# Reworking the hand-off of the transposed input chunk between TensorE, ScalarE and VectorE in the projection phase

A Trainium2 kernel in raw Bass, reviewed for correctness before it was run.

## The reference

~~~python
import numpy as np
import jax
import jax.numpy as jnp
def _softmax(x, axis=-1):
    return jax.nn.softmax(x, axis=axis)
def _gelu(x):
    return jax.nn.gelu(x, approximate=True)
def _silu(x):
    return jax.nn.silu(x)
def _sigmoid(x):
    return jax.nn.sigmoid(x)
def _layernorm(x, axis=-1, eps=1e-05):
    m = jnp.mean(x, axis=axis, keepdims=True)
    v = jnp.var(x, axis=axis, keepdims=True)
    return (x - m) / jnp.sqrt(v + eps)
def _scatter_add(tgt, idx, src, axis=0):
    return tgt.at[idx].add(src)
def _segment_sum(src, seg, n):
    return jax.ops.segment_sum(src, seg, n)
kernel_name = 'mk_seq_postln_d1_jaxref_r4_95c1f3'
def setup_inputs(seed: int=0):
    np.random.seed(seed)
    _w = jnp.asarray
    def _L0_attn_setup():
        import jax, jax.numpy as jnp
        import numpy as np
        HIDDEN = 256
        HEADS = 16
        HEAD = HIDDEN // HEADS
        def _ternary_weight(key, shape):
            g = jax.random.normal(key, shape, dtype=jnp.float32)
            return jnp.where(jnp.abs(g) < 0.6, 0.0, jnp.sign(g)).astype(jnp.float32)
        def _tlin(x, w, s, b):
            return jnp.einsum('bsh,oh->bso', x, w) * s + b
        key = jax.random.key(seed)
        ks = jax.random.split(key, 10)
        x = jax.random.normal(ks[0], (2, 512, HIDDEN), dtype=jnp.float32)
        d = {'x': x}
        names = ['q', 'k', 'v', 'o']
        for i, n in enumerate(names):
            d[f'w_{n}'] = _ternary_weight(ks[1 + i], (HIDDEN, HIDDEN))
            d[f's_{n}'] = jnp.float32(0.02)
            d[f'b_{n}'] = jax.random.normal(ks[5 + i], (HIDDEN,), dtype=jnp.float32) * 0.02
        return d
    _L0_attn_in = _L0_attn_setup()
    def _L0_ffn_setup():
        import jax, jax.numpy as jnp
        import numpy as np
        BLOCK = 16
        _GRID = jnp.array([0.0, 0.5, 1.0, 1.5, 2.0, 3.0, 4.0, 6.0], dtype=jnp.float32)
        _MID = jnp.array([0.25, 0.75, 1.25, 1.75, 2.5, 3.5, 5.0], dtype=jnp.float32)
        def fp4_quant_dequant(x):
            shape = x.shape
            xb = x.reshape(shape[:-1] + (shape[-1] // BLOCK, BLOCK))
            scale = jnp.max(jnp.abs(xb), axis=-1, keepdims=True) / 6.0
            scale = jnp.maximum(scale, jnp.float32(1e-12))
            xn = xb / scale
            idx = jnp.searchsorted(_MID, jnp.abs(xn))
            q = _GRID[idx] * jnp.sign(xn) * scale
            return q.reshape(shape)
        def fp4_linear(x, w):
            xq = fp4_quant_dequant(x)
            wq = fp4_quant_dequant(w)
            return jnp.einsum('bsk,nk->bsn', xq, wq)
        key = jax.random.key(seed)
        k1, k2, k3, k4 = jax.random.split(key, 4)
        H, I = (256, 704)
        x = jax.random.normal(k1, (4, 1024, H), dtype=jnp.float32)
        w_gate = jax.random.normal(k2, (I, H), dtype=jnp.float32) * 0.02
        w_up = jax.random.normal(k3, (I, H), dtype=jnp.float32) * 0.02
        w_down = jax.random.normal(k4, (H, I), dtype=jnp.float32) * 0.02
        return {'x': x, 'w_gate': w_gate, 'w_up': w_up, 'w_down': w_down}
    _L0_ffn_in = _L0_ffn_setup()
    _d = {'L0_attn_x': _L0_attn_in['x'], 'L0_attn_w_q': _L0_attn_in['w_q'], 'L0_attn_s_q': _L0_attn_in['s_q'], 'L0_attn_b_q': _L0_attn_in['b_q'], 'L0_attn_w_k': _L0_attn_in['w_k'], 'L0_attn_s_k': _L0_attn_in['s_k'], 'L0_attn_b_k': _L0_attn_in['b_k'], 'L0_attn_w_v': _L0_attn_in['w_v'], 'L0_attn_s_v': _L0_attn_in['s_v'], 'L0_attn_b_v': _L0_attn_in['b_v'], 'L0_attn_w_o': _L0_attn_in['w_o'], 'L0_attn_s_o': _L0_attn_in['s_o'], 'L0_attn_b_o': _L0_attn_in['b_o'], 'L0_ffn_w_gate': _L0_ffn_in['w_gate'], 'L0_ffn_w_up': _L0_ffn_in['w_up'], 'L0_ffn_w_down': _L0_ffn_in['w_down']}
    _x0 = _d['L0_attn_x']
    _d['L0_attn_x'] = jax.random.normal(jax.random.fold_in(jax.random.key(seed), 1), (8, 1024, 256), dtype=_x0.dtype)
    del _x0
    return _d
def reference(L0_attn_x, L0_attn_w_q, L0_attn_s_q, L0_attn_b_q, L0_attn_w_k, L0_attn_s_k, L0_attn_b_k, L0_attn_w_v, L0_attn_s_v, L0_attn_b_v, L0_attn_w_o, L0_attn_s_o, L0_attn_b_o, L0_ffn_w_gate, L0_ffn_w_up, L0_ffn_w_down):
    def _L0_attn_ref(x, w_q, s_q, b_q, w_k, s_k, b_k, w_v, s_v, b_v, w_o, s_o, b_o):
        import jax, jax.numpy as jnp
        import numpy as np
        HIDDEN = 256
        HEADS = 16
        HEAD = HIDDEN // HEADS
        def _ternary_weight(key, shape):
            g = jax.random.normal(key, shape, dtype=jnp.float32)
            return jnp.where(jnp.abs(g) < 0.6, 0.0, jnp.sign(g)).astype(jnp.float32)
        def _tlin(x, w, s, b):
            return jnp.einsum('bsh,oh->bso', x, w) * s + b
        B, S, H = x.shape
        def split_heads(t):
            return t.reshape(B, S, HEADS, HEAD).transpose(0, 2, 1, 3)
        q = split_heads(_tlin(x, w_q, s_q, b_q))
        k = split_heads(_tlin(x, w_k, s_k, b_k))
        v = split_heads(_tlin(x, w_v, s_v, b_v))
        scores = jnp.einsum('bhqd,bhkd->bhqk', q, k) / jnp.sqrt(jnp.float32(HEAD))
        attn = jax.nn.softmax(scores, axis=-1)
        ctx = jnp.einsum('bhqk,bhkd->bhqd', attn, v)
        ctx = ctx.transpose(0, 2, 1, 3).reshape(B, S, H)
        return _tlin(ctx, w_o, s_o, b_o)
    def _L0_ffn_ref(x, w_gate, w_up, w_down):
        import jax, jax.numpy as jnp
        import numpy as np
        BLOCK = 16
        _GRID = jnp.array([0.0, 0.5, 1.0, 1.5, 2.0, 3.0, 4.0, 6.0], dtype=jnp.float32)
        _MID = jnp.array([0.25, 0.75, 1.25, 1.75, 2.5, 3.5, 5.0], dtype=jnp.float32)
        def fp4_quant_dequant(x):
            shape = x.shape
            xb = x.reshape(shape[:-1] + (shape[-1] // BLOCK, BLOCK))
            scale = jnp.max(jnp.abs(xb), axis=-1, keepdims=True) / 6.0
            scale = jnp.maximum(scale, jnp.float32(1e-12))
            xn = xb / scale
            idx = jnp.searchsorted(_MID, jnp.abs(xn))
            q = _GRID[idx] * jnp.sign(xn) * scale
            return q.reshape(shape)
        def fp4_linear(x, w):
            xq = fp4_quant_dequant(x)
            wq = fp4_quant_dequant(w)
            return jnp.einsum('bsk,nk->bsn', xq, wq)
        gate = fp4_linear(x, w_gate)
        y = fp4_linear(x, w_up)
        h = jax.nn.silu(gate) * y
        return fp4_linear(h, w_down)
    x = L0_attn_x
    x = _layernorm(x + _L0_attn_ref(x, L0_attn_w_q, L0_attn_s_q, L0_attn_b_q, L0_attn_w_k, L0_attn_s_k, L0_attn_b_k, L0_attn_w_v, L0_attn_s_v, L0_attn_b_v, L0_attn_w_o, L0_attn_s_o, L0_attn_b_o), axis=-1)
    x = _layernorm(x + _L0_ffn_ref(x, L0_ffn_w_gate, L0_ffn_w_up, L0_ffn_w_down), axis=-1)
    return x
_drawn_inputs = setup_inputs
def setup_inputs(seed=0):
    import zlib
    import numpy as np
    out = dict(_drawn_inputs(seed))
    spreads = {}
    factors = {'L0_attn_w_q': 8.0,
     'L0_attn_b_q': 8.0,
     'L0_attn_w_k': 8.0,
     'L0_attn_b_k': 8.0,
     'L0_attn_w_v': 8.0,
     'L0_attn_b_v': 8.0,
     'L0_attn_w_o': 8.0,
     'L0_attn_b_o': 2.899}
    for name, (base, spread) in spreads.items():
        noise = np.random.default_rng([zlib.crc32(name.encode()), seed]).standard_normal(out[name].shape)
        drawn = base * np.exp(spread * noise) if base else spread * noise
        out[name] = jnp.asarray(drawn.astype(out[name].dtype))
    for name, factor in factors.items():
        out[name] = (out[name] * factor).astype(out[name].dtype)
    return out
~~~

## The kernel before

This version failed with a data race:

~~~text
PsumBankConflict: PSUM bank conflict (core 0): DVE READ(ps) and the earlier Activation READ(ps) both use PSUM bank 0, partitions 0-31, and nothing orders them: the earlier instruction is Activation instruction #4 and engine DVE is only synchronized with Activation instructions through #3. Two engines may not access one 2048-byte PSUM bank within the same 32-partition quadrant at the same time, reads included and whether or not their bytes overlap (here partitions 0-127 on Activation and 0-127 on DVE): the bank is one single-ported RAM per partition and the hardware does not arbitrate. On trn2 the NEFF runs to completion and NRT reports TRAINIUM_NC_ERROR_TYPE_PSUM_COLLISION (NRT_EXEC_COMPLETED_WITH_ERR, code 1004), a colliding read can return corrupted data and a colliding Activation or DVE write is mostly dropped; measured for every pairing of a PE write, an Activation read or write and a DVE read or write in one block, clean across quadrants and across banks. Order the two with a semaphore wait, or put them on different banks. (neuron-cc's scheduler fences such pairs, in a pass concourse does not run; Tile serializes the accesses to each PSUM bank.)
Prior Instruction I-19000 : ACT Activation out=[dt.float32@xT_set:[[2048, 128], [1, 1024]]] in=[dt.float32@ps_set:[[4096, 128], [1, 1024]], 0, 1, 0] func=ActivationFunctionType.Copy  update:S[xT_ready]++1
[cut]
~~~

Parts that the change does not touch are left out, as marked.

~~~python
import itertools
import math
from contextlib import ExitStack
from dataclasses import dataclass
from typing import Callable
import concourse.bass as bass
from concourse import mybir
F32 = mybir.dt.float32
F32R = mybir.dt.float32r
BF16 = mybir.dt.bfloat16
ALU = mybir.AluOpType
ACT = mybir.ActivationFunctionType
AX = mybir.AxisListType
P = 128
BANK = 512
NB, S, H = 8, 1024, 256
T = NB * S
NH, D = 16, 16
I = 704
BLK = 16
HC = H // P
GH = 4
NG = NH // GH
AV = 32
GP = GH // 2
HALF = P // 2
PARTS_Q = (0, 0, 1)
PARTS_K = (0, 1, 0)
SLOTS = len(PARTS_Q)
DV = D + 1
NTILES = T // P
KR = SLOTS * D
KM = KR + 2
SCORE_ORDER = (1, 3, 0, 2)
RING = 3
PR = 3
PAIRS = 3
LOADS = 16 * 4 * SLOTS
NGR = NB * NG
QH = S // BANK
SB = 16
MU = GH * (S // P)
AHEAD = 4
LEAD = 2 * AHEAD
ARRIVED = 64
EPS = 1e-5
STEP = 2.0 ** 22
BEND = (STEP / 6.0) ** 0.5
FLAT = STEP * 4.0 / 3.0
NUDGE = 1.0 - 2.0 ** -22
PRODUCTS = ((0, 0), (0, 1), (1, 0))
MIDS = ((0.25, 0.5), (0.75, 0.5), (1.25, 0.5), (1.75, 0.5), (2.5, 1.0), (3.5, 1.0), (5.0, 2.0))
# ... lines 53 to 74 left out
def steps(eng, first, lo, hi, last, unroll):
# ... lines 76 to 81 left out
    for k in range(hi, last):
        yield At(None, k, unroll)
def wait(eng, sem, n):
    if isinstance(n, int):
        if n > 0:
# ... lines 87 to 104 left out
class MaximaOut:
# ... lines 106 to 109 left out
    def split(self, nc, dve, bank, i, done):
        dve.wait_ge(self.psum, i.lin(1, 1))
        wait(dve, self.arrived, i.lin(ARRIVED))
        nc.vector.tensor_copy(self.mrow[:, 0], bank[0:MU, 0:P]).then_inc(self.chain, 1)
        dve.wait_ge(self.chain, i.lin(1, 1))
# ... lines 115 to 124 left out
def build(nc, x, w_q, s_q, b_q, w_k, s_k, b_k, w_v, s_v, b_v, w_o, s_o, b_o, w_gate, w_up, w_down, out):
    x_tok = x.rearrange("b s h -> (b s) h")
    out_tok = out.rearrange("b s h -> (b s) h")
    qk_dram = nc.dram_tensor("qk_parts", [2, 2, NB, H, S], F32, kind="Internal").ap()
    ctx_dram = nc.dram_tensor("ctx_raw", [NG, P, T], F32, kind="Internal").ap()
    rden_dram = nc.dram_tensor("rden", [NH, T], F32, kind="Internal").ap()
    with ExitStack() as ctx:
        sb = lambda name, shape, dt=F32: ctx.enter_context(nc.sbuf_tensor(name, shape, dt))
        sem = lambda name: ctx.enter_context(nc.semaphore(name))
        local = lambda inner: lambda name, shape, dt=F32: inner.enter_context(nc.sbuf_tensor(name, shape, dt))
        ps = ctx.enter_context(nc.psum_tensor("ps", [P, 8, BANK], F32))
# ... lines 136 to 153 left out
        rden_ready = sem("rden_ready")
        rden_stored = sem("rden_stored")
        c_in = [sem(f"c_in{j}") for j in range(PAIRS)]
        x_in = [sem(f"x3_in{j}") for j in range(PAIRS)]
        weights_in = [sem(f"weights_in{j}") for j in range(4)]
        qk_consts_in = sem("qk_consts_in")
        vo_consts_in = sem("vo_consts_in")
        ffn_w_in = [sem(f"ffn_w_in{j}") for j in range(3)]
        first_maxima = sem("first_maxima")
        qk_float = sem("qk_float")
        v_ready = sem("v_ready")
        wt_ready = sem("wt_ready")
        wt_split = sem("wt_split")
        scales_done = sem("scales_done")
        with ExitStack() as inner:
            sbi = local(inner)
            vals = sbi("vals", [P, NTILES, NH, DV])
            first = project(nc, sbi, sem, x_tok, (w_q, w_k, w_v, w_o), (s_q, s_k, s_v, s_o), (b_q, b_k, b_v, b_o),
                            (w_gate, w_up, w_down), amax_w, rcp_w, scales_done, qk_dram, vals, ps, ident, wT, s_all, b_col, b_row, numbers, weights_in, qk_consts_in,
                            vo_consts_in, qs, ks, stack_in, negmax, maxima_out, qk_stored, first_maxima, qk_float,
                            v_ready)
        cin = sb("cin", [P, PAIRS, 2, HC, 2 * P])
        xin = sb("xin3", [P, PAIRS, 2, H])
        wguT = sb("wguT", [P, 2, HC, 2 * I], F32R)
        wdT = sb("wdT", [P, (I + P - 1) // P, H])
        buffers = feed_buffers(sb)
        room = sb("room", [P, PR * GH * BANK])
        with ExitStack() as inner:
            second = attend(nc, local(inner), sem, room, qk_dram, vals, ctx_dram, rden_dram, ps, ident,
                            (w_gate, w_up, w_down), amax_w, rcp_w, scales_done, ffn_w_in, wguT, wdT, qs, ks, stack_in, negmax, maxima_out,
                            qk_stored, first_maxima, qk_float, v_ready, wt_ready, wt_split, craw, sums, craw_stored,
                            rden_ready, rden_stored, x_tok, cin, xin, c_in, x_in)
        third = feed(nc, sb, sem, room, buffers, x_tok, ctx_dram, rden_dram, out_tok, ps, ident, wT, s_all, b_row,
                     wguT, wdT, wt_ready, wt_split, numbers, sums, craw_stored, rden_ready, rden_stored, cin, xin,
                     c_in, x_in)
        with nc.Block() as block:
            @block.sync
            def _(sp):
                first.sync(sp)
                second.sync(sp)
                third.sync(sp)
            @block.gpsimd
            def _(pool):
                first.gpsimd(pool)
                second.gpsimd(pool)
                third.gpsimd(pool)
            @block.tensor
            def _(pe):
                first.tensor(pe)
                second.tensor(pe)
                third.tensor(pe)
            @block.scalar
            def _(act):
                first.scalar(act)
                second.scalar(act)
                third.scalar(act)
            @block.vector
            def _(dve):
                first.vector(dve)
                second.vector(dve)
                third.vector(dve)
def project(nc, sb, sem, x_tok, ws, ss, bs, ffn_ws, amax_w, rcp_w, scales_done, qk_dram, vals, ps, ident, wT, s_all, b_col, b_row, numbers, weights_in,
            qk_consts_in, vo_consts_in, qs, ks, stack_in, negmax, maxima_out, qk_stored, first_maxima, qk_float, v_ready):
    C = BANK
    NCH = T // C
    TJ = C // P
    MAX_FROM = S // C + 2
    MAX_PER = 4
    TURN = MAX_FROM + MU // MAX_PER
    LAST = NTILES - S // P
    MX, QK, VV = 2, 4, 6
    w_nat = (vals[:, LAST:].rearrange("p t h d -> p (t h d)")[:, 0:4 * HC * H]
             .rearrange("p (m c h) -> p m c h", m=4, c=HC))
    xh = qs[:, 2].rearrange("p j n -> p (j n)").rearrange("p (s c n) -> p s c n", s=2, c=HC)
    wqk = sb("wqk", [P, 2, 2, HC, H], F32R)
    xin = sb("xin", [P, 2, TJ, H])
    xT = sb("xT", [P, 2, HC, C])
    xl = sb("xl", [P, 2, HC, C], F32R)
    qf = sb("qf", [P, 2, C])
    parts = sb("parts", [P, 2, 4, 2, C], F32R)
    stage = sb("stage", [P, 8 * H])
    stage_in = sem("stage_in")
    halfmax = sb("halfmax", [P, 2, 2, MU])
    ident_zero = sem("ident_zero")
    ident_ready = sem("ident_ready")
    numbers_ready = sem("numbers_ready")
    v_ones = sem("v_ones")
    wT_psum = sem("wT_psum")
    wT_ready = sem("wT_ready")
    w_split = sem("w_split")
    x_in = [sem(f"x_in{j}") for j in range(2)]
    xT_psum = sem("xT_psum")
    xT_ready = sem("xT_ready")
    xh_ready = sem("xh_ready")
    x_split = sem("x_split")
    qk_psum = sem("qk_psum")
    qk_split = sem("qk_split")
    ones_ready = sem("ones_ready")
    v_psum = sem("v_psum")
    max_psum = sem("max_psum0")
    max_read = sem("max_read0")
    max_whole = sem("max_whole0")
    def units(i):
        if i.k < MAX_FROM:
            return []
        first = (i.k - MAX_FROM) * MAX_PER
        return range(first, min(first + MAX_PER, MU + LEAD))
    def unit_at(u):
        group, n = divmod(u, MU)
        return group, n // (2 * GP), (n // 2) % GP, n % 2
    def scale_job(i):
        return {MAX_FROM - 2: 0, MAX_FROM - 1: 1, NCH - 2: 2}.get(i.k)
    def staged(job):
        if job == 2:
            return stage[:, 0:HC * I]
        return stage[0:I // 8, :]
    def chunks():
        return (At(None, k, 2) for k in range(NCH))
    def load_chunk(eng, i):
        eng.dma_start(xin[:, i.slot(2)], x_tok[bass.ds(i.lin(C), C), :].rearrange("(j p) h -> p j h", p=P)
                      ).then_inc(x_in[i.slot(2)], 16)
    def sync(sp):
        def load_weights(m):
            sp.dma_start(w_nat[:, m], ws[m].rearrange("(c p) i -> p c i", p=P)).then_inc(weights_in[m], 16)
        load_weights(0)
        load_chunk(sp, At(None, 0, 2))
        load_weights(1)
        load_weights(2)
        load_chunk(sp, At(None, 1, 2))
        load_weights(3)
        def first_groups(i):
            group = {MAX_FROM - 2: 0, MAX_FROM: 1}.get(i.k)
            if group is not None:
                sp.wait_ge(ones_ready, 2)
                for n in range(S // C):
                    sp.wait_ge(qk_stored[n], 64)
                load_stacks(sp, At(None, group, RING), qk_dram, qs, ks, stack_in)
        def stage_weights(job):
            if job is None:
                return
            wait(sp, scales_done, 3 * job)
            src = (ffn_ws[2].rearrange("(c p) i -> p c i", p=P) if job == 2
                   else ffn_ws[job].rearrange("(j p) h -> p j h", p=I // 8))
            dst = staged(job).rearrange("p (c i) -> p c i", c=src.shape[1])
            sp.dma_start(dst, src).then_inc(stage_in, 16)
        for i in chunks():
            stage_weights(scale_job(i))
            if i.k == TURN:
                maxima_out.into_stack(sp, qs, At(None, 0, RING), first_maxima, 1)
            for m in range(4):
                sp.wait_ge(qk_split, i.lin(4, m + 1))
                half = qk_dram[m // 2].rearrange("t b (c p) n -> b c p t n", p=P)
                half = half[bass.ds(i.turn(2, 1), 1), m % 2, :, :, i.slot(2) * C:(i.slot(2) + 1) * C]
                sp.dma_start(half.rearrange("b p t n -> (b p) t n"),
                             parts[:, i.slot(2), m].bitcast(F32)).then_inc(qk_stored[i.slot(2)], 16)
            first_groups(i)
    def gpsimd(pool):
        nc.gpsimd.memset(ident[:, :], 0.0).then_inc(ident_zero, 1)
        pool.wait_ge(ident_zero, 1)
        nc.gpsimd.affine_select(out=ident[:, :], in_=ident[:, :], compare_op=ALU.not_equal, fill=1.0, base=0,
                                pattern=[[-1, P]], channel_multiplier=1).then_inc(ident_ready, 1)
        for m in range(2):
            pool.dma_start(s_all[:, m:m + 1], ss[m].partition_broadcast(P)).then_inc(qk_consts_in, 16)
            pool.dma_start(b_col[:, m], bs[m].rearrange("(c p) -> p c", p=P),
                           allow_slow_non_contiguous=True).then_inc(qk_consts_in, 16)
        for m in range(2, 4):
            pool.dma_start(s_all[:, m:m + 1], ss[m].partition_broadcast(P)).then_inc(vo_consts_in, 16)
            pool.dma_start(b_row[:, m - 2], bs[m].partition_broadcast(P)).then_inc(vo_consts_in, 16)
        pool.wait_ge(ident_ready, 1)
        nc.gpsimd.memset(vals[:, 0:LAST, :, D:DV], 1.0).then_inc(v_ones, 1)
        for n, value in enumerate((EPS, -0.5, 1e-12, FLAT)):
            nc.gpsimd.memset(numbers[:, n:n + 1], value).then_inc(numbers_ready, 1)
        pool.wait_ge(v_ones, 1)
        pool.wait_ge(numbers_ready, 4)
        for half in range(2):
            top = half * HALF
            nc.gpsimd.memset(ks[top + P // 4:top + HALF, :, :, :].bitcast(F32), 1.0).then_inc(ones_ready, 1)
        pool.wait_ge(ones_ready, 2)
        pool.wait_ge(wT_psum, 4)
        nc.gpsimd.memset(vals[:, LAST:, :, D:DV], 1.0).then_inc(v_ones, 1)
    def tensor(pe):
        def weights_by_input(m):
            pe.wait_ge(weights_in[m], 16)
            for c in range(HC):
                for o in range(HC):
                    last = nc.tensor.transpose(ps[:, 2 + m, c * H + o * P:c * H + (o + 1) * P],
                                               w_nat[:, m, o, c * P:(c + 1) * P], ident[:, :])
            last.then_inc(wT_psum, 1)
        def transpose_x(i):
            pe.wait_ge(x_in[i.slot(2)], i.turn(2, 16, 16))
            wait(pe, x_split, i.lin(1))
            for c in range(HC):
                for j in range(TJ):
                    last = nc.tensor.transpose(ps[:, c, j * P:(j + 1) * P],
                                               xin[:, i.slot(2), j, c * P:(c + 1) * P], ident[:, :])
            last.then_inc(xT_psum, 1)
        pe.wait_ge(ident_ready, 1)
        weights_by_input(0)
        transpose_x(At(None, 0, 2))
        for m in range(1, 4):
            weights_by_input(m)
        pe.wait_ge(wT_ready, 4)
        pe.wait_ge(w_split, 2)
        def max_unit(i, k):
            if k >= len(units(i)):
                return
            u = units(i)[k]
            group, t, pair, bank = unit_at(u)
            if u % MU == 0:
                pe.wait_ge(stack_in[group], LOADS)
            if group == 1:
                pe.wait_ge(first_maxima, 1)
            wait(pe, max_read, u)
            for half in range(2):
                rows = slice(half * HALF, half * HALF + KR)
                last = nc.tensor.matmul(ps[:, MX + half, :], qs[rows, group, pair, t * P:(t + 1) * P],
                                        ks[rows, group, pair, bank * BANK:(bank + 1) * BANK],
                                        start=True, stop=True)
            last.then_inc(max_psum, 1)
        def queries_and_keys(i, m):
            wait(pe, qk_float, i.lin(4, m - 1))
            wait(pe, qk_split, i.lin(4, m - 1))
            for n, (a, b) in enumerate(PRODUCTS):
                if m == 0:
                    pe.wait_ge(x_split if b else xh_ready, i.lin(1, 1))
                x_half = xl if b else xh
                for c in range(HC):
                    last = nc.tensor.matmul(ps[:, QK + m % 2, :], wqk[:, a, m // 2, c, (m % 2) * P:(m % 2 + 1) * P],
                                            x_half[:, i.slot(2), c, :], start=n == 0 and c == 0,
                                            stop=n == len(PRODUCTS) - 1 and c == HC - 1)
            last.then_inc(qk_psum, 1)
        def values(i, j):
            if j % 2 == 0:
                wait(pe, v_ready, i.lin(2, j // 2 - 1))
            for c in range(HC):
                last = nc.tensor.matmul(ps[:, VV + j // 2, (j % 2) * H:(j % 2 + 1) * H],
                                        xT[:, i.slot(2), c, j * P:(j + 1) * P], wT[:, 0, c, :],
                                        start=c == 0, stop=c == HC - 1)
            if j % 2 == 1:
                last.then_inc(v_psum, 1)
        for i in chunks():
            if i.plus(1).ok(NCH):
                transpose_x(i.plus(1))
            if i.k == TURN:
                pe.wait_ge(max_whole, 1)
                maxima_out.transpose(nc, ps[:, MX], negmax, ident, At(None, 0, RING))
            pe.wait_ge(xT_ready, i.lin(1, 1))
            queries_and_keys(i, 0)
            max_unit(i, 0)
            queries_and_keys(i, 1)
            queries_and_keys(i, 2)
            max_unit(i, 1)
            queries_and_keys(i, 3)
            values(i, 0)
            max_unit(i, 2)
            values(i, 1)
            values(i, 2)
            max_unit(i, 3)
            values(i, 3)
    def scalar(act):
        def copy_xT(i):
            act.wait_ge(xT_psum, i.lin(1, 1))
            if i.plus(2).ok(NCH):
                load_chunk(act, i.plus(2))
            wait(act, v_psum, i.lin(2, -2))
            nc.scalar.activation(xh[:, i.slot(2)], ps[:, 0:2, :], ACT.Copy).then_inc(xh_ready, 1)
            nc.scalar.activation(xT[:, i.slot(2)], ps[:, 0:2, :], ACT.Copy).then_inc(xT_ready, 1)
        def copy_weights(m):
            act.wait_ge(wT_psum, m + 1)
            dst = wqk[:, 0, m] if m < 2 else wT[:, m - 2]
            nc.scalar.activation(dst, ps[:, 2 + m, :].rearrange("p (c o) -> p c o", c=HC),
                                 ACT.Copy).then_inc(wT_ready, 1)
        copy_weights(0)
        copy_xT(At(None, 0, 2))
        for m in range(1, 4):
            copy_weights(m)
        act.wait_ge(qk_consts_in, 64)
        for i in chunks():
            if i.plus(1).ok(NCH):
                copy_xT(i.plus(1))
            wait(act, qk_stored[i.slot(2)], i.turn(2, 64))
            for m in range(4):
                act.wait_ge(qk_psum, i.lin(4, m + 1))
                wait(act, qk_split, i.lin(4, m - 1))
                nc.scalar.activation(qf[:, m % 2], ps[:, QK + m % 2, :], ACT.Identity,
                                     bias=b_col[:, m // 2, m % 2:m % 2 + 1],
                                     scale=s_all[:, m // 2:m // 2 + 1])
                nc.scalar.activation(parts[:, i.slot(2), m, 0], ps[:, QK + m % 2, :], ACT.Identity,
                                     bias=b_col[:, m // 2, m % 2:m % 2 + 1],
                                     scale=s_all[:, m // 2:m // 2 + 1]).then_inc(qk_float, 1)
    def vector(dve):
        def take_max(i, k):
            if k < len(units(i)):
                u = units(i)[k]
                group, t, pair, bank = unit_at(u)
                dve.wait_ge(max_psum, u + 1)
                both = halfmax[:, group, bank].rearrange("p (a n) -> p a n", a=2)
                nc.vector.tensor_reduce(both[:, :, pair * (S // P) + t:pair * (S // P) + t + 1], ps[:, MX:MX + 2, :],
                                        AX.X, ALU.max, negate=True).then_inc(max_read, 1)
        def whole_max(group, tiles, done):
            whole, first, second = (a.rearrange("p (h t) -> p h t", t=S // P)[:, :, 0:tiles]
                                    for a in (negmax[:, group], halfmax[:, group, 0], halfmax[:, group, 1]))
            dve.wait_ge(max_read, done)
            nc.vector.tensor_tensor(whole, first, second, ALU.min).then_inc(max_whole, 1)
        def split_x(i):
            dve.wait_ge(xh_ready, i.lin(1, 1))
            nc.vector.tensor_tensor(xl[:, i.slot(2)], ps[:, 0:2, :], xh[:, i.slot(2)].bitcast(F32),
                                    ALU.subtract).then_inc(x_split, 1)
        def split_weights(m):
            dve.wait_ge(wT_ready, m + 1)
            nc.vector.tensor_tensor(wqk[:, 1, m], ps[:, 2 + m, :].rearrange("p (c o) -> p c o", c=HC),
                                    wqk[:, 0, m].bitcast(F32), ALU.subtract).then_inc(w_split, 1)
        def split_qk(i, m):
            p = parts[:, i.slot(2), m]
            dve.wait_ge(qk_float, i.lin(4, m + 1))
            nc.vector.tensor_tensor(p[:, 1], qf[:, m % 2], p[:, 0].bitcast(F32),
                                    ALU.subtract).then_inc(qk_split, 1)
        def weight_scales(job):
            if job is None:
                return
            w = staged(job).rearrange("p (n e) -> p n e", e=BLK)
            np_, nb = w.shape[0], w.shape[1]
            dve.wait_ge(stage_in, 16 * (job + 1))
            nc.vector.tensor_reduce(amax_w[0:np_, job, 0:nb], w, AX.X, ALU.max,
                                    apply_absolute_value=True).then_inc(scales_done, 1)
            dve.wait_ge(scales_done, 3 * job + 1)
            nc.vector.tensor_scalar(amax_w[0:np_, job, 0:nb], amax_w[0:np_, job, 0:nb], 1.0 / 6.0, 1e-12,
                                    ALU.mult, ALU.max).then_inc(scales_done, 1)
            dve.wait_ge(scales_done, 3 * job + 2)
            nc.vector.reciprocal(rcp_w[0:np_, job, 0:nb], amax_w[0:np_, job, 0:nb]).then_inc(scales_done, 1)
        def values(i, n):
            dve.wait_ge(v_psum, i.lin(2, n + 1))
            for j in (2 * n, 2 * n + 1):
                last = nc.vector.scalar_tensor_tensor(
                    out=vals[:, i.k * TJ + j, :, 0:D],
                    in0=ps[:, VV + n, (j % 2) * H:(j % 2 + 1) * H].rearrange("p (h d) -> p h d", d=D),
                    scalar=s_all[:, 2:3], in1=b_row[:, 0].rearrange("p (h d) -> p h d", d=D),
                    op0=ALU.mult, op1=ALU.add)
            last.then_inc(v_ready, 1)
        split_weights(0)
        split_x(At(None, 0, 2))
        split_weights(1)
        dve.wait_ge(vo_consts_in, 64)
        dve.wait_ge(wT_psum, 4)
        for i in chunks():
            if i.plus(1).ok(NCH):
                split_x(i.plus(1))
            if i.k == TURN:
                whole_max(0, S // P, MU)
                maxima_out.split(nc, dve, ps[:, MX], At(None, 0, RING), first_maxima)
            split_qk(i, 0)
            take_max(i, 0)
            split_qk(i, 1)
            split_qk(i, 2)
            take_max(i, 1)
            split_qk(i, 3)
            take_max(i, 2)
            values(i, 0)
            take_max(i, 3)
            values(i, 1)
            weight_scales(scale_job(i))
        whole_max(1, LEAD // GH, MU + LEAD)
    return Programs(sync, gpsimd, tensor, scalar, vector)
def ffn_weight_jobs(wgu, wd):
    np_ = wgu.shape[0]
    return [(wgu[:, 0].rearrange("p j (n e) -> p (j n) e", e=BLK), np_, 8 * H // BLK),
            (wgu[:, 1].rearrange("p j (n e) -> p (j n) e", e=BLK), np_, 8 * H // BLK),
            (wd[:, :, :].rearrange("p c (n e) -> p (c n) e", e=BLK), P, HC * I // BLK)]
def invert_sums(nc, dve, i, sums, craw_stored, rden_ready):
    for qh in range(QH):
        dve.wait_ge(craw_stored[qh], i.lin(32, 32))
    nc.vector.reciprocal(sums[:, :, :], sums[:, :, :]).then_inc(rden_ready, 1)
def store_rden(sp, i, rden_dram, sums, rden_ready, rden_stored):
    sp.wait_ge(rden_ready, i.lin(1, 1))
    n = i.lin(1)
    for qh in range(QH):
        dst = rden_dram[bass.ds((n % NG) * GH, GH), bass.ds((n // NG) * S + qh * BANK, BANK)]
        sp.dma_start(dst.rearrange("h (s n) -> h s n", s=SB), sums[:, qh]).then_inc(rden_stored, 16)
def load_context(sp, i, ctx_dram, rden_dram, cin, c_in):
    n = (i.k // 2) % PAIRS
    raw = ctx_dram.rearrange("(c g) (h a) t -> c (g h) a t", c=HC, a=AV)[:, :, 0:D, :]
    rden = rden_dram.rearrange("(c h) t -> c h t", c=HC)
    for c in range(HC):
        sp.dma_start(cin[:, n, 0, c], raw[c, :, :, bass.ds(i.lin(P), 2 * P)]).then_inc(c_in[n], 16)
        sp.dma_start(cin[:, n, 1, c], rden[c, :, bass.ds(i.lin(P), 2 * P)].unsqueeze(1)
                     .to_broadcast([NH // HC, D, 2 * P])).then_inc(c_in[n], 16)
def load_x(sp, i, x_tok, xin, x_in):
    n = (i.k // 2) % PAIRS
    sp.dma_start(xin[:, n], x_tok[bass.ds(i.lin(P), 2 * P), :].rearrange("(j p) h -> p j h", p=P)
                 ).then_inc(x_in[n], 16)
def load_stacks(eng, i, qk_dram, qs, ks, stack_in):
    n = i.slot(RING)
    for side, stack, order in ((0, qs, PARTS_Q), (1, ks, PARTS_K)):
        groups = qk_dram[side].rearrange("t b (g j a d) n -> t (b g) a d j n", d=D, a=2, j=GP)
        for j, part in enumerate(order):
            for half in range(2):
                src = groups[part, bass.ds(i.lin(1), 1), half].rearrange("x d j n -> (x d) j n")
                at = half * HALF + j * D
                eng.dma_start(stack[at:at + D, n].bitcast(F32), src).then_inc(stack_in[n], 16)
def attend(nc, sb, sem, room, qk_dram, vals, ctx_dram, rden_dram, ps, ident, ffn_ws, amax_w, rcp_w,
           scales_done, ffn_w_in, wguT, wdT, qs, ks, stack_in, negmax, maxima_out, qk_stored, first_maxima, qk_float, v_ready, wt_ready, wt_split, craw, sums,
           craw_stored, rden_ready, rden_stored, x_tok, cin, xin, c_in, x_in):
    KT = S // P
    ST = QH * KT
    SRING = 3
    MX, SC, PV = 0, 4, 7
    IC = (I + P - 1) // P
    WB = I // 8
    FQ_STEPS = 6 * (2 * len(MIDS) + 5)
    prob = room[:, :].rearrange("p (r h n) -> p r h n", r=PR, h=GH)
    wgu = sb("wgu", [WB, 2, 8, H])
    wd = sb("wd", [P, HC, I])
    fq = [sb(f"fq{j}", [P, 4 * H]) for j in range(3)]
    max_psum = sem("max_psum")
    max_read = sem("max_read")
    score_psum = sem("score_psum")
    prob_ready = sem("prob_ready")
    pv_done = sem("pv_done")
    craw_ready = sem("craw_ready")
    fq_chain = sem("fq_chain")
    wt_psum = sem("wt_psum")
    def projections_done(eng):
        for j in range(2):
            eng.wait_ge(qk_stored[j], 64 * (T // BANK // 2))
        eng.wait_ge(v_ready, 2 * (T // BANK))
    def alone(i):
        return i.k == NGR - 1
    def score_bank(i, n):
        return n % PV if alone(i) else SC + (i.k * ST * GH + n) % SRING
    def prob_slot(i, s):
        return (i.k * ST + s) % PR
    def scores_due(i, n):
        return max(n - (PV - 1), 0) if alone(i) else n - (SRING - 1)
    def items():
        for g in range(1, NGR):
            for u in range(LEAD if g == 1 else 0, MU):
                yield g, u
                if u == 0 and g > 1:
                    yield g - 1, None
        yield NGR - 1, None
    item = {which: n for n, which in enumerate(items())}
    def groups():
        return (At(None, k, RING) for k in range(-1, NGR))
    def maxima(i, s):
        if s < ST - AHEAD:
            return i.plus(1), 2 * (s + AHEAD)
        return i.plus(2), 2 * (s - (ST - AHEAD))
    def sync(sp):
        projections_done(sp)
        for j in range(2):
            sp.dma_start(wgu[:, j], ffn_ws[j].rearrange("(j p) h -> p j h", p=WB)).then_inc(ffn_w_in[j], 16)
        sp.dma_start(wd[:, :, :], ffn_ws[2].rearrange("(c p) i -> p c i", p=P)).then_inc(ffn_w_in[2], 16)
        def store(i, qh):
            sp.wait_ge(craw_ready, i.lin(QH, qh + 1))
            n = i.lin(1)
            sp.dma_start(ctx_dram[bass.ds(n % NG, 1), :, bass.ds((n // NG) * S + qh * BANK, BANK)]
                         .rearrange("a p n -> (a p) n"), craw[:, qh]).then_inc(craw_stored[qh], 16)
            if qh == 0:
                wait(sp, rden_stored, i.lin(16 * QH))
            sp.dma_start(sums[:, qh], craw[D:P:AV, qh, :].rearrange("h (s n) -> h s n", s=SB)
                         ).then_inc(craw_stored[qh], 16)
        for i in groups():
            if i.ok(NGR - 2):
                wait(sp, pv_done, i.lin(ST))
                load_stacks(sp, i.plus(2), qk_dram, qs, ks, stack_in)
            if i.plus(-1).ok(NGR):
                store_rden(sp, i.plus(-1), rden_dram, sums, rden_ready, rden_stored)
            if i.ok(NGR):
                store(i, 0)
            if i.ok(NGR - 1):
                maxima_out.into_stack(sp, qs, i.plus(1), max_read, item[i.k + 1, None] + 1)
            if i.k == NGR - 1:
                for qh in range(QH):
                    sp.wait_ge(craw_stored[qh], 32 * (NGR - 1))
                sp.wait_ge(rden_stored, 16 * QH * (NGR - 1))
                sp.wait_ge(pv_done, ST * (NGR - NG))
                for n in range(0, 2 * (PAIRS - 1), 2):
                    load_context(sp, At(None, n, 2), ctx_dram, rden_dram, cin, c_in)
                    load_x(sp, At(None, n, 2), x_tok, xin, x_in)
            if i.ok(NGR):
                store(i, 1)
    def tensor(pe):
        def max_due(i, u):
            if u == 0:
                pe.wait_ge(stack_in[i.slot(RING)], i.turn(RING, LOADS, LOADS))
            wait(pe, max_read, item[i.k, u] - 1)
        def max_bank(i, u, bank):
            half, pair, t = max_tile_at(u)
            rows = slice(half * HALF, half * HALF + KR)
            return nc.tensor.matmul(ps[:, MX + 2 * (item[i.k, u] % 2) + bank, :],
                                    qs[rows, i.slot(RING), pair, t * P:(t + 1) * P],
                                    ks[rows, i.slot(RING), pair, bank * BANK:(bank + 1) * BANK],
                                    start=True, stop=True)
        def transpose_max(i):
            wait(pe, max_read, max(item[i.k, None] - 1, item[i.k, MU - 1] + 1))
            maxima_out.transpose(nc, ps[:, MX + 2 * (item[i.k, None] % 2)], negmax, ident, i)
        def score_tile(i, s, n):
            slot = i.slot(RING)
            if s == 0 and n == 0:
                pe.wait_ge(maxima_out.arrived, i.lin(ARRIVED, ARRIVED))
            wait(pe, prob_ready, i.lin(ST * GH, scores_due(i, s * GH + n)))
            qh, kt = divmod(s, KT)
            pair, half = divmod(SCORE_ORDER[n], 2)
# ... lines 657 to 671 left out
        def values(i, s, half):
            qh, kt = divmod(s, KT)
            cols = slice(half * BANK // 2, (half + 1) * BANK // 2)
            if half == 0:
                pe.wait_ge(prob_ready, i.lin(ST * GH, (s + 1) * GH))
                if kt == 0:
                    wait(pe, craw_ready, i.lin(QH, qh))
            for h in range(GH):
                last = nc.tensor.matmul(ps[h * AV:h * AV + DV, PV, cols],
# ... lines 681 to 724 left out
    def scalar(act):
        def exps(i, s, tiles):
            wait(act, pv_done, i.lin(ST, s - (PR - 1)))
            for n in tiles:
                act.wait_ge(score_psum, i.lin(ST * GH, s * GH + n + 1))
# ... lines 730 to 732 left out
        def copy_values(i, qh):
            act.wait_ge(pv_done, i.lin(ST, (qh + 1) * KT))
            wait(act, craw_stored[qh], i.lin(32))
            nc.scalar.activation(craw[:, qh], ps[:, PV, :], ACT.Copy).then_inc(craw_ready, 1)
        for i in groups():
# ... lines 738 to 819 left out
def feed_buffers(sb):
    IC = (I + P - 1) // P
    NBX, NBH = H // BLK, I // BLK
# ... lines 823 to 840 left out
def feed(nc, sb, sem, room, buffers, x_tok, ctx_dram, rden_dram, out_tok, ps, ident, wT, s_all, b_row, wguT, wdT,
         wt_ready, wt_split, numbers, sums, craw_stored, rden_ready, rden_stored, cin, xin, c_in, x_in):
    NT = T // P
    IC = (I + P - 1) // P
    DN, WO, HT, GU, XT = 0, 1, 2, 4, 7
    U = 6
    NBX, NBH = H // BLK, I // BLK
# ... lines 848 to 869 left out
    def due(eng, name, n):
        wait(eng, sems[name], min(n, NT) if isinstance(n, int) else n)
    def each(eng):
        return (At(None, k, U) for k in range(NT + 7))
# ... lines 874 to 947 left out
    def scalar(act):
# ... lines 949 to 953 left out
        def output(t):
            due(act, "rstd2_ready", t.lin(1, 1))
            shift(t, 1, "shift2_chain")
            wait(act, stored[t.slot(2)], t.turn(2, 16))
            nc.scalar.activation(fin[:, t.slot(2)], z[:, t.slot(2)], ACT.Identity, bias=centre[:, 1, 1:2],
                                 scale=rstd[:, 1, 1:2]).then_inc(sems["fin_ready"], 1)
# ... lines 960 to 1106 left out
    def gpsimd(pool):
# ... lines 1108 to 1113 left out
        for i in each(pool):
# ... lines 1115 to 1141 left out
            if t.ok(NT):
# ... lines 1143 to 1145 left out
                due(pool, "hgrid_ready", t.lin(1, 1))
                wait(pool, sems["hT_psum"], t.lin(2))
                nc.gpsimd.tensor_tensor(hq[:, :].rearrange("p (n e) -> p n e", e=BLK),
                                        hg[:, :].rearrange("p (n e) -> p n e", e=BLK),
# ... lines 1150 to 1157 left out
_INS = ["x", "w_q", "s_q", "b_q", "w_k", "s_k", "b_k", "w_v", "s_v", "b_v", "w_o", "s_o", "b_o"]
def kernel(**inputs):
# ... lines 1160 to 1166 left out
    for name in names:
# ... lines 1168 to 1171 left out
        args.append(nc.dram_tensor(f"in_{name}_dram", a.shape, _mybir.dt.from_np(a.dtype), kind="ExternalInput").ap())
    args.append(nc.dram_tensor("out_0_dram", (NB, S, H), F32, kind="ExternalOutput").ap())
# ... lines 1174 to 1177 left out
~~~

## The change

The projection phase transposes each 512-token chunk of x into PSUM banks 0 and 1. ScalarE then makes an fp32r copy `xh` and an exact fp32 copy `xT`, and VectorE forms the residual `xl` for split-precision products. The change makes VectorE take the exact value from `xT` in SBUF, so ScalarE is the only reader of those two banks. TensorE may then refill the banks as soon as ScalarE's second copy is done.

~~~diff
--- before.py
+++ after.py
@@ -340,9 +340,9 @@
                                                w_nat[:, m, o, c * P:(c + 1) * P], ident[:, :])
             last.then_inc(wT_psum, 1)
         def transpose_x(i):
             pe.wait_ge(x_in[i.slot(2)], i.turn(2, 16, 16))
-            wait(pe, x_split, i.lin(1))
+            wait(pe, xT_ready, i.lin(1))
             for c in range(HC):
                 for j in range(TJ):
                     last = nc.tensor.transpose(ps[:, c, j * P:(j + 1) * P],
                                                xin[:, i.slot(2), j, c * P:(c + 1) * P], ident[:, :])
@@ -455,10 +455,10 @@
                                     for a in (negmax[:, group], halfmax[:, group, 0], halfmax[:, group, 1]))
             dve.wait_ge(max_read, done)
             nc.vector.tensor_tensor(whole, first, second, ALU.min).then_inc(max_whole, 1)
         def split_x(i):
-            dve.wait_ge(xh_ready, i.lin(1, 1))
-            nc.vector.tensor_tensor(xl[:, i.slot(2)], ps[:, 0:2, :], xh[:, i.slot(2)].bitcast(F32),
+            dve.wait_ge(xT_ready, i.lin(1, 1))
+            nc.vector.tensor_tensor(xl[:, i.slot(2)], xT[:, i.slot(2)], xh[:, i.slot(2)].bitcast(F32),
                                     ALU.subtract).then_inc(x_split, 1)
         def split_weights(m):
             dve.wait_ge(wT_ready, m + 1)
             nc.vector.tensor_tensor(wqk[:, 1, m], ps[:, 2 + m, :].rearrange("p (c o) -> p c o", c=HC),
~~~

## The check

The check is the build for the chip, then a run in the instruction-level simulator with its race detector on. The run must end, and the outputs must be finite and agree with the reference within bounds. The ways it can end:

A. it passes
B. a data race: two accesses to the same memory (SBUF, PSUM or DRAM) that nothing orders, a PSUM bank conflict among them
C. a semaphore race: a wait that different increments can meet, or an increment or clear that is not ordered with a wait and can change what the wait sees
D. deadlock or hang: instructions wait on each other for ever, whether the build finds the cycle, the simulator stops, or the run times out
E. NaN or inf turns up in an output or on the way
F. wrong values: finite, but they differ from the reference by more than the check allows
G. a read of memory that was never written or still holds another tile's data, or an access out of bounds
H. the build refuses the kernel: no space, an operand or instruction that the hardware rules do not allow, or a check of the builder such as low-precision accumulation
I. the chip stops the program with an error

## The review, before the run

**PSUM banks 0 and 1.** TensorE writes them in `transpose_x`, and ScalarE reads them twice in `copy_xT`. VectorE no longer touches them in this phase, which removes the reported pair. The refill for chunk i waits `wait(pe, xT_ready, i.lin(1))`. Count i means the `xT` copy of chunk i-1 is complete, and the `xh` copy precedes it on ScalarE. Chunk 0 waits for nothing, correctly. ScalarE reads chunk i only after `xT_psum` reaches i+1.

**`xT` gains a reader (two slots).**
- Read after write: `split_x` waits `xT_ready` at i+1, which the copy of chunk i signals.
- Write after read: `copy_xT(i+2)` waits `v_psum` at 2(i+2)-2 = 2i+2, so both value halves of chunk i are done. TensorE reaches them only after `queries_and_keys(i, 0)` has waited `x_split` at i+1. VectorE's read of slot i is therefore ordered through TensorE. The same chain covers `xh`.

**`xl`.** `split_x(i)` overwrites the slot that TensorE read at chunk i-2. `xT_ready` at i+1 implies that ScalarE passed `v_psum` at 2i-2, so all products of chunk i-2 are finished.

**Lost ordering.** TensorE no longer waits `x_split` before a transpose. The old wait protected VectorE's PSUM read, which is gone. `xl` readiness is still waited in `queries_and_keys` at `m == 0`.

**Deadlock.**
- At the start, TensorE issues `weights_by_input(0)` and `transpose_x(0)`. ScalarE runs `copy_weights(0)` and `copy_xT(0)`, then VectorE's `split_x(0)` proceeds.
- In the steady state, `transpose_x(i+1)` needs `copy_xT(i)`, issued one trip earlier on ScalarE.
- At `TURN` = 12, `transpose_x(13)` is issued before `pe.wait_ge(max_whole, 1)`, and `copy_xT(13)` needs `v_psum` 24, which chunks 0 to 11 supply. VectorE then passes `split_x(13)` and reaches `whole_max`. No cycle appears.

**Semaphores.** `xT_ready` has one incrementer, 16 increments in ScalarE order. All waits on it are monotone.

**Other bank sharing in this phase.**
- Banks 2 and 3: `split_weights` follows the matching `wT_ready`. TensorE waits `wT_ready` 4 and `w_split` 2 before reuse.
- Banks 4 and 5: only ScalarE reads them after the weights, and `split_qk` uses `qf` and `parts` in SBUF. TensorE waits `qk_float` at 4i+m-1, the second read of the tile two back.
- Banks 6 and 7: only VectorE reads them, guarded by `v_ready` at 2i-1 and 2i.
- The maxima transpose into bank 2 waits `max_whole`, which follows `max_read` at 32. The next max unit waits `first_maxima`.

**Move into the next phase.** Slot 2 of `qs`, where `xh` lives, is reloaded for group 2 only after `projections_done` on the sync engine. That requires `v_ready` 32, after the last split and the last products. TensorE has also waited `xT_ready` 16 before it leaves the chunk loop.

**`qk_stored[0]` at 64 during chunk 2.** Stores of chunk 2 share this semaphore. ScalarE already waited for 64 before filling `parts` for chunk 2, so a mix of the two chunks cannot meet that wait.

**Shapes, dtypes, rules.** `xT[:, slot]`, `xh[:, slot]` and `xl[:, slot]` are all `[128, 2, 512]`. The two SBUF inputs both start at partition 0, so the different-quadrant hang described in the Trainium skill's VectorE page does not apply. No space is added.

**Numerics.** `xT` is an fp32 ACT.Copy of the same PSUM words, so `xl` keeps its value. The output is still written as F32R, as the matmul needs.

**Least trusted place.** The old run stopped at VectorE's conflict with ScalarE instruction 4, so it proves nothing about later code. The omitted parts of `attend` and `feed` are the remaining exposure. One case is gate and up: 2·704 columns starting at bank 4 share bank 5, and both ScalarE and VectorE may read it. The visible waits elsewhere are careful, and nothing visible points to a second conflict.

Chances: A 80%, B 9%, C 2%, D 2%, E 1%, F 4%, G 1%, H 1%, I 0%.

Forecast: A

## The result

The version failed with a data race.

~~~text
RaceCondition: Single-core race (core 0)
READ(vals) without proper synchronization with prior op WRITE(vals) which is Pool instruction #23, but this READ is only synchronized with Pool instructions through #22.
Prior Instruction I-1477 :  PL Memset wait:S[wT_psum]>=4 out=[dt.float32@vals_set+15248:[[17408, 128], [17, 128]]] mode=Const constant=1065353216  update:S[v_ones]++1
Current Instruction I-14787 :  PE Matmult wait:S[craw_ready]>=56 out=[dt.float32@ps_set+3584:[[4096, 17], [1, 256]]] in=[dt.float32@room_set+2048:[[6144, 128], [1, 256]], dt.float32@vals_set+15232:[[17408, 128], [1, 17]]] start_tensor_calc=True stop_tensor_calc=False tile_size=(128, 32) tile_position=(0, 0) 
~~~

## The repair

A later version passed the same check. Against the failing version:

~~~diff
--- before.py
+++ after.py
@@ -404,18 +404,19 @@
             queries_and_keys(i, 2)
             max_unit(i, 1)
             queries_and_keys(i, 3)
             values(i, 0)
             max_unit(i, 2)
             values(i, 1)
             values(i, 2)
             max_unit(i, 3)
             values(i, 3)
+        pe.wait_ge(v_ones, 2)
     def scalar(act):
         def copy_xT(i):
             act.wait_ge(xT_psum, i.lin(1, 1))
             if i.plus(2).ok(NCH):
                 load_chunk(act, i.plus(2))
             wait(act, v_psum, i.lin(2, -2))
             nc.scalar.activation(xh[:, i.slot(2)], ps[:, 0:2, :], ACT.Copy).then_inc(xh_ready, 1)
             nc.scalar.activation(xT[:, i.slot(2)], ps[:, 0:2, :], ACT.Copy).then_inc(xT_ready, 1)
         def copy_weights(m):
~~~

## Why

**The fault.** The ones column of the last eight tiles of `vals` is written by Pool, and TensorE reads it later without being ordered after that write.

`project` borrows `vals[:, LAST:]` as `w_nat` for the raw weights, so the ones column is filled in two parts:
- `nc.gpsimd.memset(vals[:, 0:LAST, :, D:DV], 1.0).then_inc(v_ones, 1)`
- `nc.gpsimd.memset(vals[:, LAST:, :, D:DV], 1.0).then_inc(v_ones, 1)`, issued after `pool.wait_ge(wT_psum, 4)`

The only wait on `v_ones` is Pool's own `pool.wait_ge(v_ones, 1)`. The value 2 is raised and nobody waits for it. `v_ones` is created inside `project` and is not passed on to `attend` or `feed`.

**The message, worked out.**
- One partition of `vals` holds 64·16·17 = 17408 words.
- `LAST` is 64 − 8 = 56, so the tail starts at word 56·272 = 15232, and its first ones element is at 15232 + 16 = 15248. That is the written address, and the count of 128 is 8 tiles times 16 heads. The write is therefore the second memset.
- The reader waits for `craw_ready` at 56. From `i.lin(QH, qh)` with `QH` = 2, this is group 28 with `qh` = 0.
- Group 28 is batch 28 // 4 = 7, head group 0. Word 15232 is tile 56, head 0, and the read covers all 17 columns, the ones column included. The output at 3584 = 7·512 is bank `PV`.

So the reader is the first `values` matmul of the last batch.

**Why only there.** The first memset is ordered by a chain. Pool waits for `v_ones` 1 before the `ks` memsets that raise `ones_ready`. The sync engine waits for `ones_ready` 2 before it loads the first stacks, and TensorE waits for `stack_in`. That covers tiles 0 to 55. The second memset comes after the `ones_ready` increments, so the chain does not reach it. `projections_done` waits only for `qk_stored` and `v_ready`, and `v_ready` covers VectorE's writes to columns 0 to 15.

**The change under review.** It did not bring this in. It edits `transpose_x` and `split_x`, and neither the old wait on `x_split` nor the new one on `xT_ready` can carry Pool's last memset. The `vals` and `v_ones` lines are the same on both sides. The earlier run stopped at the PSUM conflict. This run got past that conflict and as far as group 28.

**The repair.** The one added line, `pe.wait_ge(v_ones, 2)`, stands after TensorE's chunk loop and before anything TensorE does in `attend`. Only Pool raises `v_ones`, and the second increment is issued after Pool has waited for the first. The value 2 therefore means that both memsets are complete. All `values` matmuls of `attend` follow in TensorE's stream, so this is a real ordering and not a silenced check.

It cannot block. Of what the memset waits for, only `wT_psum` comes from another engine, and TensorE raises it to 4 before the chunk loop. The version with this line passed, and the other lines of the repair diff are context.

**Not settled.** The exact instruction behind Pool #22 is not counted out here. The Pool part of `attend` is left out above, but the message shows that nothing in it had ordered the memset before this read.

## On a chip

The ordering is missing on a chip too: the Trainium skill's overview page ("Trainium Architecture — The Big Picture") says that the engines run in parallel and synchronise only through semaphores. By the code, harm is improbable, because the memset waits for nothing but Pool's own earlier instructions and `wT_psum` 4, and the read comes after all chunks and 28 groups. If the memset did come late, softmax sums of batch 7 would be built from leftover contents instead of ones: raw weights, except in heads 8 to 15 of tile 63, whose ones words lie past the 2048 words that `w_nat` takes; no chip run is shown.

## The review in hindsight

The review cleared the edited PSUM banks and `xT`, and the run bears this out as far as it got. The step that fell short is "Move into the next phase". What it says of "Slot 2 of `qs`, where `xh` lives" holds by the printed code, but it follows no other SBUF buffer across the boundary. `vals` also crosses into `attend`, and the review never asks who writes its column `D`.

Its paragraph "Semaphores" covers `xT_ready` alone, and no other paragraph names `v_ones`: "`xT_ready` has one incrementer, 16 increments in ScalarE order." The same count for `v_ones` gives two increments and a single wait, at 1, by Pool itself. All of `project` is printed, and the parameter list of `attend` shows that `v_ones` does not leave it. The second memset is also Pool's last instruction in `project`, so no later signal there could stand in for it.

The conclusion "nothing visible points to a second conflict" therefore assumed that the visible code had been swept. The matmul into `ps[h * AV:h * AV + DV, PV, cols]` has `DV` rows, which pointed to a read of the ones column. The omitted Pool code of `attend` could still have supplied an ordering, so the visible lines gave strong suspicion rather than proof.

The review did observe that the old run "proves nothing about later code", then gave B 9%.

## What to carry to other kernels

When a race detector stops at its first finding, the code after that point is unchecked, so a correct fix of the finding says nothing about the rest. For every semaphore, compare the highest value raised with the highest value that another engine waits for; where nobody waits for the last increment, look for the other signal, if there is one, that orders each reader after that write. When one buffer is initialised in two parts because its tail was borrowed as scratch, check that the order which protects the first part also reaches the second.
